# Moving the dense half of layer 1 and some of the next tile's transposes in among the interaction products

A Trainium2 kernel in raw Bass, reviewed for correctness before it was run.

## The reference

~~~python
import numpy as np
import jax
import jax.numpy as jnp
def _softmax(x, axis=-1):
    return jax.nn.softmax(x, axis=axis)
def _gelu(x):
    return jax.nn.gelu(x, approximate=True)
def _silu(x):
    return jax.nn.silu(x)
def _sigmoid(x):
    return jax.nn.sigmoid(x)
def _layernorm(x, axis=-1, eps=1e-05):
    m = jnp.mean(x, axis=axis, keepdims=True)
    v = jnp.var(x, axis=axis, keepdims=True)
    return (x - m) / jnp.sqrt(v + eps)
def _scatter_add(tgt, idx, src, axis=0):
    return tgt.at[idx].add(src)
def _segment_sum(src, seg, n):
    return jax.ops.segment_sum(src, seg, n)
kernel_name = 'mk_dlrm_tower_d1_rec_r8_2b502e'
def setup_inputs(seed: int=0):
    np.random.seed(seed)
    _w = jnp.asarray
    def _rec_inputs():
        import jax
        import jax.numpy as jnp
        _tk = jax.random.key(seed)
        ids = jnp.stack([jax.random.randint(jax.random.fold_in(_tk, 200 + f), (512,), 0, v, jnp.int32) for f, v in enumerate([12500, 12500, 1000, 125000, 1250, 12500, 1250, 12500, 1250, 12500, 1000, 12500, 1000, 1000, 1250, 1000, 1000, 12500, 1250, 12500, 1250, 1250, 1250, 1250, 1000, 1000])], axis=1)
        tbl_0 = 0.05 * jax.random.normal(jax.random.fold_in(_tk, 500 + 0), (12500, 128), jnp.float32)
        tbl_1 = 0.05 * jax.random.normal(jax.random.fold_in(_tk, 500 + 1), (12500, 128), jnp.float32)
        tbl_2 = 0.05 * jax.random.normal(jax.random.fold_in(_tk, 500 + 2), (1000, 128), jnp.float32)
        tbl_3 = 0.05 * jax.random.normal(jax.random.fold_in(_tk, 500 + 3), (125000, 128), jnp.float32)
        tbl_4 = 0.05 * jax.random.normal(jax.random.fold_in(_tk, 500 + 4), (1250, 128), jnp.float32)
        tbl_5 = 0.05 * jax.random.normal(jax.random.fold_in(_tk, 500 + 5), (12500, 128), jnp.float32)
        tbl_6 = 0.05 * jax.random.normal(jax.random.fold_in(_tk, 500 + 6), (1250, 128), jnp.float32)
        tbl_7 = 0.05 * jax.random.normal(jax.random.fold_in(_tk, 500 + 7), (12500, 128), jnp.float32)
        tbl_8 = 0.05 * jax.random.normal(jax.random.fold_in(_tk, 500 + 8), (1250, 128), jnp.float32)
        tbl_9 = 0.05 * jax.random.normal(jax.random.fold_in(_tk, 500 + 9), (12500, 128), jnp.float32)
        tbl_10 = 0.05 * jax.random.normal(jax.random.fold_in(_tk, 500 + 10), (1000, 128), jnp.float32)
        tbl_11 = 0.05 * jax.random.normal(jax.random.fold_in(_tk, 500 + 11), (12500, 128), jnp.float32)
        tbl_12 = 0.05 * jax.random.normal(jax.random.fold_in(_tk, 500 + 12), (1000, 128), jnp.float32)
        tbl_13 = 0.05 * jax.random.normal(jax.random.fold_in(_tk, 500 + 13), (1000, 128), jnp.float32)
        tbl_14 = 0.05 * jax.random.normal(jax.random.fold_in(_tk, 500 + 14), (1250, 128), jnp.float32)
        tbl_15 = 0.05 * jax.random.normal(jax.random.fold_in(_tk, 500 + 15), (1000, 128), jnp.float32)
        tbl_16 = 0.05 * jax.random.normal(jax.random.fold_in(_tk, 500 + 16), (1000, 128), jnp.float32)
        tbl_17 = 0.05 * jax.random.normal(jax.random.fold_in(_tk, 500 + 17), (12500, 128), jnp.float32)
        tbl_18 = 0.05 * jax.random.normal(jax.random.fold_in(_tk, 500 + 18), (1250, 128), jnp.float32)
        tbl_19 = 0.05 * jax.random.normal(jax.random.fold_in(_tk, 500 + 19), (12500, 128), jnp.float32)
        tbl_20 = 0.05 * jax.random.normal(jax.random.fold_in(_tk, 500 + 20), (1250, 128), jnp.float32)
        tbl_21 = 0.05 * jax.random.normal(jax.random.fold_in(_tk, 500 + 21), (1250, 128), jnp.float32)
        tbl_22 = 0.05 * jax.random.normal(jax.random.fold_in(_tk, 500 + 22), (1250, 128), jnp.float32)
        tbl_23 = 0.05 * jax.random.normal(jax.random.fold_in(_tk, 500 + 23), (1250, 128), jnp.float32)
        tbl_24 = 0.05 * jax.random.normal(jax.random.fold_in(_tk, 500 + 24), (1000, 128), jnp.float32)
        tbl_25 = 0.05 * jax.random.normal(jax.random.fold_in(_tk, 500 + 25), (1000, 128), jnp.float32)
        _rk = jax.random.fold_in(_tk, 7)
        r_dense_features = -0.000520686 + 1.00062 * jax.random.normal(jax.random.fold_in(_rk, 101), (512, 128), jnp.float32)
        W_top1 = 0.0405887 * jax.random.normal(jax.random.fold_in(_tk, 801), (607, 512), jnp.float32)
        W_top2 = 0.0441942 * jax.random.normal(jax.random.fold_in(_tk, 802), (512, 256), jnp.float32)
        W_top3 = 0.0625 * jax.random.normal(jax.random.fold_in(_tk, 803), (256, 1), jnp.float32)
        b_top1 = jnp.zeros((512,), jnp.float32)
        b_top2 = jnp.zeros((256,), jnp.float32)
        return (r_dense_features, ids, tbl_0, tbl_1, tbl_2, tbl_3, tbl_4, tbl_5, tbl_6, tbl_7, tbl_8, tbl_9, tbl_10, tbl_11, tbl_12, tbl_13, tbl_14, tbl_15, tbl_16, tbl_17, tbl_18, tbl_19, tbl_20, tbl_21, tbl_22, tbl_23, tbl_24, tbl_25, W_top1, b_top1, W_top2, b_top2, W_top3)
    r_dense_features, ids, tbl_0, tbl_1, tbl_2, tbl_3, tbl_4, tbl_5, tbl_6, tbl_7, tbl_8, tbl_9, tbl_10, tbl_11, tbl_12, tbl_13, tbl_14, tbl_15, tbl_16, tbl_17, tbl_18, tbl_19, tbl_20, tbl_21, tbl_22, tbl_23, tbl_24, tbl_25, W_top1, b_top1, W_top2, b_top2, W_top3 = _rec_inputs()
    def _L0_rec_setup():
        import jax, jax.numpy as jnp
        import numpy as np
        F = 26
        key = jax.random.key(seed)
        k1, k2 = jax.random.split(key)
        B, D = (2048, 128)
        dense_features = jax.random.normal(k1, (B, D), dtype=jnp.float32)
        sparse_features = jax.random.normal(k2, (B, F, D), dtype=jnp.float32)
        return {'dense_features': dense_features, 'sparse_features': sparse_features}
    _L0_rec_all = _L0_rec_setup()
    _L0_rec_in = {k: v for k, v in _L0_rec_all.items() if k in ()}
    del _L0_rec_all
    return {'r_dense_features': r_dense_features, 'ids': ids, 'tbl_0': tbl_0, 'tbl_1': tbl_1, 'tbl_2': tbl_2, 'tbl_3': tbl_3, 'tbl_4': tbl_4, 'tbl_5': tbl_5, 'tbl_6': tbl_6, 'tbl_7': tbl_7, 'tbl_8': tbl_8, 'tbl_9': tbl_9, 'tbl_10': tbl_10, 'tbl_11': tbl_11, 'tbl_12': tbl_12, 'tbl_13': tbl_13, 'tbl_14': tbl_14, 'tbl_15': tbl_15, 'tbl_16': tbl_16, 'tbl_17': tbl_17, 'tbl_18': tbl_18, 'tbl_19': tbl_19, 'tbl_20': tbl_20, 'tbl_21': tbl_21, 'tbl_22': tbl_22, 'tbl_23': tbl_23, 'tbl_24': tbl_24, 'tbl_25': tbl_25, 'W_top1': W_top1, 'b_top1': b_top1, 'W_top2': W_top2, 'b_top2': b_top2, 'W_top3': W_top3}
def reference(r_dense_features, ids, tbl_0, tbl_1, tbl_2, tbl_3, tbl_4, tbl_5, tbl_6, tbl_7, tbl_8, tbl_9, tbl_10, tbl_11, tbl_12, tbl_13, tbl_14, tbl_15, tbl_16, tbl_17, tbl_18, tbl_19, tbl_20, tbl_21, tbl_22, tbl_23, tbl_24, tbl_25, W_top1, b_top1, W_top2, b_top2, W_top3):
    import jax
    import jax.numpy as jnp
    def _L0_rec_ref(dense_features, sparse_features):
        import jax, jax.numpy as jnp
        import numpy as np
        F = 26
        B, D = dense_features.shape
        combined = jnp.concatenate((dense_features[:, None, :], sparse_features), axis=1)
        interactions = jnp.einsum('bfd,bgd->bfg', combined, combined)
        iu, ju = jnp.triu_indices(F + 1, k=1)
        interactions_flat = interactions[:, iu, ju]
        return jnp.concatenate((dense_features, interactions_flat), axis=1)
    e = jnp.stack([tbl_0[ids[:, 0]], tbl_1[ids[:, 1]], tbl_2[ids[:, 2]], tbl_3[ids[:, 3]], tbl_4[ids[:, 4]], tbl_5[ids[:, 5]], tbl_6[ids[:, 6]], tbl_7[ids[:, 7]], tbl_8[ids[:, 8]], tbl_9[ids[:, 9]], tbl_10[ids[:, 10]], tbl_11[ids[:, 11]], tbl_12[ids[:, 12]], tbl_13[ids[:, 13]], tbl_14[ids[:, 14]], tbl_15[ids[:, 15]], tbl_16[ids[:, 16]], tbl_17[ids[:, 17]], tbl_18[ids[:, 18]], tbl_19[ids[:, 19]], tbl_20[ids[:, 20]], tbl_21[ids[:, 21]], tbl_22[ids[:, 22]], tbl_23[ids[:, 23]], tbl_24[ids[:, 24]], tbl_25[ids[:, 25]]], axis=1)
    z = _L0_rec_ref(r_dense_features, e)
    z = z.reshape(z.shape[0], -1)
    h = jnp.concatenate([z, r_dense_features], axis=1)
    h = jnp.maximum(h @ W_top1 + b_top1, 0.0)
    h = jnp.maximum(h @ W_top2 + b_top2, 0.0)
    y = h @ W_top3
    return y
_drawn_inputs = setup_inputs
def setup_inputs(seed=0):
    import zlib
    import numpy as np
    out = dict(_drawn_inputs(seed))
    spreads = {'b_top1': (0.0, 0.1), 'b_top2': (0.0, 0.1)}
    factors = {}
    for name, (base, spread) in spreads.items():
        noise = np.random.default_rng([zlib.crc32(name.encode()), seed]).standard_normal(out[name].shape)
        drawn = base * np.exp(spread * noise) if base else spread * noise
        out[name] = jnp.asarray(drawn.astype(out[name].dtype))
    for name, factor in factors.items():
        out[name] = (out[name] * factor).astype(out[name].dtype)
    return out
~~~

## The kernel before

This version passed the check below.

~~~python
from contextlib import ExitStack
import numpy as np
import concourse.bass as bass
from concourse import mybir
F32 = mybir.dt.float32
F16 = mybir.dt.float16
BF16 = mybir.dt.bfloat16
I32 = mybir.dt.int32
ALU = mybir.AluOpType
ACT = mybir.ActivationFunctionType
P = 128
BATCH = 512
D = 128
TABLES = 26
SLOTS = TABLES + 1
SLOT_PITCH = 32
HID1, HID2 = 512, 256
TILES = BATCH // P
RESIDENT = 6
GATHERED = TABLES - RESIDENT
GROUP = 4
LOAD_GROUPS = [range(f, min(f + GROUP, GATHERED)) for f in range(0, GATHERED, GROUP)]
NG = len(LOAD_GROUPS)
ROWS_PER_PART = 8
MAX_RESIDENT_ROWS = 2048
KEPT = 3
QUADS = 4
MATMULS = P // QUADS
HALF = (SLOTS - 1) // 2
ROW_PITCH = 40
K_ROWS = 9
K_PAIRS = K_ROWS * HALF
K_TILES = SLOTS // K_ROWS
AFTER_DENSE, AFTER_PAIRS, AFTER_LAYER1, AFTER_LAYER2 = range(4)
FILL = [[[0], [1], [2], [3, 4]]] * (TILES - 2) + [[[0], [1], [2], []]]
LOOKUPS = [(0, 0, 4, 0), (1, 0, 4, 1), (2, 0, 4, 0), (3, 0, 3, 1), (4, 0, 3, 0), (5, 0, 2, 1),
           (5, 2, 3, 1), (3, 3, 4, 1), (4, 3, 4, 0), (5, 3, 4, 1)]
EARLY_GROUPS = {2: [0, 1, 2, 3], 3: [4]}
AT_END = {0: 6, 1: 7}
BEFORE_GROUP = {3: 8, 4: 9}
WARM_UP = 9
B1, B2, W3, ROW_ID = 0, HID1 // P, HID1 // P + HID2 // P, HID1 // P + 2 * (HID2 // P)
N_COLS = ROW_ID + ROWS_PER_PART
def build(nc, dense_t, ids, resident_ids, resident, gathered, w1_pairs, w1_dense, w2, columns, out):
    part_rows = resident[0].shape[0] // ROWS_PER_PART
    assert all(t.shape[0] == part_rows * ROWS_PER_PART <= MAX_RESIDENT_ROWS for t in resident)
    assert part_rows <= P
    with ExitStack() as ctx:
        def sb(name, shape, dt=F32):
            return ctx.enter_context(nc.sbuf_tensor(name, shape, dt))
        def sem(name):
            return ctx.enter_context(nc.semaphore(name))
        ids_sb = sb("ids_sb", [P, TILES, GATHERED], I32)
        emb = sb("emb", [P, 2, GATHERED, D])
        ident = sb("ident", [P, P])
        table = sb("table", [part_rows, RESIDENT, ROWS_PER_PART * D])
        rest = sb("rest", [part_rows, KEPT, ROWS_PER_PART * D])
        low = sb("low", [part_rows, KEPT, ROWS_PER_PART, D], BF16)
        ids_i = sb("ids_i", [part_rows, RESIDENT, BATCH], I32)
        ids_h = sb("ids_h", [part_rows, 2, BATCH], F16)
        mask = sb("mask", [part_rows, KEPT, ROWS_PER_PART, BATCH], BF16)
        known = sb("known", [D, 1 + RESIDENT, BATCH])
        xT = sb("xT", [D, 2, MATMULS, QUADS, SLOT_PITCH])
        inter_s = sb("inter_s", [P, SLOTS * (ROW_PITCH + 1) + 1])
        pairs_s = sb("pairs_s", [P, K_TILES, K_PAIRS])
        pairs = sb("pairs", [P, K_TILES, P])
        w1p_sb = sb("w1p_sb", [P, K_TILES, HID1])
        w1d_sb = sb("w1d_sb", [P, 2, HID1])
        w1_sum = sb("w1_sum", [P, HID1])
        w2_sb = sb("w2_sb", [P, HID1 // P, HID2])
        col_sb = sb("col_sb", [P, N_COLS])
        h1 = sb("h1", [P, HID1 // P, P])
        h2 = sb("h2", [P, HID2 // P, P])
        first = sb("first", [1, 2])
        y_row = sb("y_row", [1, BATCH])
        prod = ctx.enter_context(nc.psum_tensor("prod", [P, MATMULS, SLOT_PITCH], F32))
        half_bank = [prod[:, h * MATMULS // 2:(h + 1) * MATMULS // 2, :].rearrange("p j g -> p (j g)")
                     for h in range(2)]
        bank = [ctx.enter_context(nc.psum_tensor(f"bank{i}", [P, 512], F32)) for i in range(6)]
        t_bank = [bank[3], bank[4], bank[5], bank[0], bank[1]]
        pt_bank = [bank[2], half_bank[0], half_bank[1]]
        l1_bank = [bank[0], bank[1]]
        l2_bank = half_bank
        y_bank = bank[2]
        s_ids = sem("s_ids")
        s_idb = [sem(f"s_idb{r}") for r in range(RESIDENT)]
        s_table = [sem(f"s_table{r}") for r in range(RESIDENT)]
        s_dense = sem("s_dense")
        s_w1p = sem("s_w1p")
        s_w1d = sem("s_w1d")
        s_w2 = sem("s_w2")
        s_col = sem("s_col")
        s_gather = [[sem(f"s_gather{b}_{g}") for g in range(NG)] for b in range(2)]
        s_first = sem("s_first")
        s_zero = sem("s_zero")
        s_ident = sem("s_ident")
        s_pad = sem("s_pad")
        s_w1sum = sem("s_w1sum")
        s_idh = sem("s_idh")
        s_mask = sem("s_mask")
        s_rest = sem("s_rest")
        s_low = sem("s_low")
        s_look = sem("s_look")
        s_known = sem("s_known")
        s_tr = sem("s_tr")
        s_pack = [sem(f"s_pack{g}") for g in range(NG)]
        s_pack_end = sem("s_pack_end")
        s_pack_known = sem("s_pack_known")
        s_prod = sem("s_prod")
        s_blk = sem("s_blk")
        s_wrap = sem("s_wrap")
        s_pick_dve = sem("s_pick_dve")
        s_pick_act = sem("s_pick_act")
        s_ptr = sem("s_ptr")
        s_pair_dve = sem("s_pair_dve")
        s_pair_act = sem("s_pair_act")
        s_l1 = sem("s_l1")
        s_h1_act = sem("s_h1_act")
        s_h1_dve = sem("s_h1_dve")
        s_l2 = sem("s_l2")
        s_h2_act = sem("s_h2_act")
        s_h2_dve = sem("s_h2_dve")
        s_l3 = sem("s_l3")
        s_y = sem("s_y")
        s_out = sem("s_out")
        blocks = inter_s[:, 0:SLOTS * ROW_PITCH].rearrange("s (g f) -> s g f", f=ROW_PITCH)
        def upper_halves(words):
            return words.bitcast(BF16).rearrange("p (k d two) -> p k d two", k=ROWS_PER_PART, two=2)[:, :, :, 1]
        def by_row(words):
            return words.rearrange("p (k d) -> p k d", k=ROWS_PER_PART)
        def partners(k):
            first = (ROW_PITCH + 1) * K_ROWS * k + 1
            rows = inter_s[:, first:first + K_ROWS * (ROW_PITCH + 1)]
            return rows.rearrange("s (g f) -> s g f", g=K_ROWS)[:, :, 0:HALF]
        def picked(k):
            return pairs_s[:, k, :].rearrange("s (g f) -> s g f", g=K_ROWS)
        def slots(t, first, n):
            return xT[:, t % 2, :, :, first:first + n].rearrange("d j q f -> d q j f")
        def pack(t, g, half=None):
            n = len(LOAD_GROUPS[g])
            js = slice(0, MATMULS) if half is None else slice(half * MATMULS // 2, (half + 1) * MATMULS // 2)
            return (slots(t, 1 + RESIDENT + LOAD_GROUPS[g].start, n)[:, :, js, :],
                    t_bank[g][:, 0:n * P].rearrange("d (f q j) -> d q j f", f=n, q=QUADS)[:, :, js, :])
        def look_dst(n):
            _, first, end, b = LOOKUPS[n]
            return half_bank[b][:, 0:(end - first) * P]
        def lookups_for(t):
            return max(n + 1 for n, (_, first, end, _) in enumerate(LOOKUPS) if first <= t < end)
        def lookups_before(t):
            return RESIDENT + sum(t > u for u in AT_END) + (len(BEFORE_GROUP) if t == TILES - 1 else 0)
        block = ctx.enter_context(nc.Block())
        @block.sync
        def _(sp):
            sp.dma_start(ids_sb[:], ids.rearrange("(t s) f -> s t f", s=P)).then_inc(s_ids, 16)
            for r in range(RESIDENT):
                if r >= 1:
                    sp.dma_start(ids_i[:, r, :], resident_ids[r].partition_broadcast(part_rows)).then_inc(s_idb[r], 16)
                sp.dma_start(table[:, r, :], resident[r].rearrange("(p k) d -> p (k d)", k=ROWS_PER_PART)
                             ).then_inc(s_table[r], 16)
            sp.dma_start(known[:, 0, :], dense_t).then_inc(s_dense, 16)
            sp.dma_start(w1d_sb[:], w1_dense.rearrange("(c p) n -> p c n", p=P)).then_inc(s_w1d, 16)
            sp.dma_start(w1p_sb[0:K_PAIRS], w1_pairs.rearrange("(k p) n -> p k n", p=K_PAIRS)).then_inc(s_w1p, 16)
            sp.dma_start(w2_sb[:], w2.rearrange("(c p) n -> p c n", p=P)).then_inc(s_w2, 16)
            sp.wait_ge(s_y, TILES)
            sp.dma_start(out.rearrange("b o -> o b"), y_row[:]).then_inc(s_out, 16)
            sp.wait_ge(s_out, 16)
        @block.gpsimd
        def _(pool):
            nc.gpsimd.memset(ident[:], 0.0).then_inc(s_zero, 1)
            pool.wait_ge(s_zero, 1)
            nc.gpsimd.affine_select(out=ident[:], in_=ident[:], compare_op=ALU.not_equal, fill=1.0, base=0,
                                    pattern=[[-1, P]], channel_multiplier=1).then_inc(s_ident, 1)
            for b in range(2):
                nc.gpsimd.memset(xT[:, b, :, :, SLOTS:SLOT_PITCH], 0.0).then_inc(s_pad, 1)
            pool.wait_ge(s_ids, 16)
            for t in range(TILES):
                for g in range(NG):
                    if t >= 2:
                        pool.wait_ge(s_tr, NG * (t - 2) + g + 1)
                    for f in LOAD_GROUPS[g]:
                        nc.gpsimd.indirect_dma_start(
                            out=emb[:, t % 2, f, :], out_offset=None, in_=gathered[f],
                            in_offset=bass.IndirectOffsetOnAxis(ap=ids_sb[:, t, f:f + 1], axis=0),
                        ).then_inc(s_gather[t % 2][g], 16)
        @block.tensor
        def _(pe):
            def look_up(n):
                r, first, end, b = LOOKUPS[n]
                samples = slice(first * P, end * P)
                before = [m for m in range(n) if LOOKUPS[m][3] == b]
                if before:
                    pe.wait_ge(s_known, before[-1] + 1)
                pe.wait_ge(s_table[r], 16)
                for part in range(3):
                    if part == 1:
                        pe.wait_ge(s_rest, r + 1)
                    if part == 2:
                        pe.wait_ge(s_low, r + 1)
                    src = [upper_halves(table[:, r, :]), upper_halves(rest[:, r % KEPT, :]), low[:, r % KEPT]][part]
                    for k in range(ROWS_PER_PART):
                        if part == 0:
                            pe.wait_ge(s_mask, r * ROWS_PER_PART + k + 1)
                        mm = nc.tensor.matmul(look_dst(n), src[:, k, :], mask[:, r % KEPT, k, samples],
                                              start=(part == 0 and k == 0),
                                              stop=(part == 2 and k == ROWS_PER_PART - 1))
                mm.then_inc(s_look, 1)
            def turn(t, g):
                if t >= 1 and g in (3, 4):
                    pe.wait_ge((s_h1_act, s_h1_dve)[g - 3], t)
                pe.wait_ge(s_gather[t % 2][g], (t // 2 + 1) * 16 * len(LOAD_GROUPS[g]))
                for i, f in enumerate(LOAD_GROUPS[g]):
                    mm = nc.tensor.transpose(t_bank[g][:, i * P:(i + 1) * P],
                                             emb[:, t % 2, f, :], ident[:])
                mm.then_inc(s_tr, 1)
            def fill(t, place):
                for g in FILL[t][place] if t + 1 < TILES else ():
                    turn(t + 1, g)
            def interact(t):
                pe.wait_ge(s_pad, 2)
                pe.wait_ge(s_pack_known, t + 2)
                for g in range(NG):
                    pe.wait_ge(s_pack[g], t + 1)
                for i in range(MATMULS):
                    if i == MATMULS // 2:
                        pe.wait_ge(s_pack_end, t + 1)
                        pe.wait_ge(s_known, lookups_before(t))
                    for q in range(QUADS):
                        x = xT[:, t % 2, i, q, :]
                        mm = nc.tensor.matmul(prod[SLOT_PITCH * q:SLOT_PITCH * (q + 1), i, 0:SLOTS],
                                              x, x[:, 0:SLOTS], start=True, stop=True)
                mm.then_inc(s_prod, 1)
            def mlp(t):
                pe.wait_ge(s_w1sum, 1)
                pe.wait_ge(s_w1p, 16)
                def layer1(n, weights, x, last):
                    return nc.tensor.matmul(l1_bank[n // 2][:, (n % 2) * P:(n % 2 + 1) * P],
                                            weights[:, n * P:(n + 1) * P], x,
                                            start=(weights is w1_sum and n % 2 == 0), stop=last,
                                            skip_group_check=True)
                for n in range(HID1 // P):
                    layer1(n, w1_sum, known[:, 0, t * P:(t + 1) * P], False)
                fill(t, AFTER_DENSE)
                for k in range(K_TILES):
                    if k == K_TILES - 1:
                        pe.wait_ge(s_pick_dve, t + 1)
                    else:
                        pe.wait_ge(s_pick_act, t * 2 + k + 1)
                    if k == 0 and t >= 1:
                        pe.wait_ge(s_y, t)
                    nc.tensor.transpose(pt_bank[k][0:K_PAIRS, 0:P], pairs_s[:, k, :], ident[:]).then_inc(s_ptr, 1)
                    if k == 0:
                        fill(t, AFTER_PAIRS)
                pe.wait_ge(s_pair_act, t * 2 + 1)
                for n in range(HID1 // P):
                    layer1(n, w1p_sb[0:K_PAIRS, 0, :], pairs[0:K_PAIRS, 0, :], False)
                for n in range(HID1 // P):
                    for k in range(1, K_TILES):
                        if n == 0 and k == 1:
                            pe.wait_ge(s_pair_act, t * 2 + 2)
                        elif n == 0:
                            pe.wait_ge(s_pair_dve, t + 1)
                        mm = layer1(n, w1p_sb[0:K_PAIRS, k, :], pairs[0:K_PAIRS, k, :], k == K_TILES - 1)
                    if n % 2:
                        mm.then_inc(s_l1, 1)
                fill(t, AFTER_LAYER1)
                pe.wait_ge(s_w2, 16)
                for half in range(2):
                    pe.wait_ge((s_h1_act, s_h1_dve)[half], t + 1)
                    for m in range(HID2 // P):
                        for c in (2 * half, 2 * half + 1):
                            mm = nc.tensor.matmul(l2_bank[m][:, 0:P], w2_sb[:, c, m * P:(m + 1) * P], h1[:, c, :],
                                                  start=(c == 0), stop=(c == HID1 // P - 1))
                        if half == 1:
                            mm.then_inc(s_l2, 1)
                fill(t, AFTER_LAYER2)
                for m in range(HID2 // P):
                    pe.wait_ge((s_h2_act, s_h2_dve)[m], t + 1)
                    mm = nc.tensor.matmul(y_bank[0:1, 0:P], col_sb[:, W3 + m:W3 + m + 1], h2[:, m, :],
                                          start=(m == 0), stop=(m == HID2 // P - 1))
                mm.then_inc(s_l3, 1)
            pe.wait_ge(s_ident, 1)
            for _ in range(WARM_UP):
                nc.tensor.matmul(half_bank[1][:, 0:P], ident[:], ident[:], start=True, stop=True)
            for r in range(RESIDENT):
                look_up(r)
                for g in EARLY_GROUPS.get(r, ()):
                    turn(0, g)
            for t in range(TILES):
                interact(t)
                mlp(t)
                if t + 2 == TILES:
                    for g in range(3, NG):
                        look_up(BEFORE_GROUP[g])
                        turn(t + 1, g)
                elif t + 1 < TILES:
                    look_up(AT_END[t])
        @block.vector
        def _(dve):
            def pack_group(t, g):
                dve.wait_ge(s_tr, t * NG + g + 1)
                if t >= 2:
                    dve.wait_ge(s_prod, t - 1)
                if g < NG - 1:
                    nc.vector.tensor_copy(*pack(t, g)).then_inc(s_pack[g], 1)
                else:
                    nc.vector.tensor_copy(*pack(t, g, 0)).then_inc(s_pack[g], 1)
                    nc.vector.tensor_copy(*pack(t, g, 1)).then_inc(s_pack_end, 1)
            def fill(t, place):
                for g in FILL[t][place] if t + 1 < TILES else ():
                    if g % 2 == 0:
                        pack_group(t + 1, g)
            nc.vector.memset(first[:], 0.0).then_inc(s_first, 1)
            dve.wait_ge(s_col, 16)
            for r in range(RESIDENT):
                dve.wait_ge(s_idh, r + 1)
                if r >= KEPT:
                    dve.wait_ge(s_look, r - KEPT + 1)
                for k in range(ROWS_PER_PART):
                    nc.vector.tensor_scalar(mask[:, r % KEPT, k, :], ids_h[:, r % 2, :],
                                            col_sb[0:part_rows, ROW_ID + k:ROW_ID + k + 1], None,
                                            ALU.is_equal).then_inc(s_mask, 1)
                dve.wait_ge(s_table[r], 16)
                nc.vector.tensor_tensor(by_row(rest[:, r % KEPT, :]), by_row(table[:, r, :]),
                                        upper_halves(table[:, r, :]), ALU.subtract).then_inc(s_rest, 1)
                dve.wait_ge(s_rest, r + 1)
                nc.vector.tensor_tensor(low[:, r % KEPT], by_row(rest[:, r % KEPT, :]),
                                        upper_halves(rest[:, r % KEPT, :]), ALU.subtract).then_inc(s_low, 1)
            dve.wait_ge(s_w1d, 16)
            nc.vector.tensor_tensor(w1_sum[:], w1d_sb[:, 0, :], w1d_sb[:, 1, :], ALU.add).then_inc(s_w1sum, 1)
            for t in range(TILES):
                dve.wait_ge(s_prod, t + 1)
                if t >= 1:
                    dve.wait_ge(s_pick_act, t * 2)
                for rows in (slice(0, K_ROWS), slice(K_ROWS, SLOTS)):
                    nc.vector.transpose(blocks[:, rows, 0:MATMULS],
                                        prod[:, :, rows].rearrange("p j g -> p g j")).then_inc(s_blk, 1)
                dve.wait_ge(s_blk, 2 * t + 2)
                nc.vector.tensor_copy(blocks[:, SLOTS - HALF:SLOTS, SLOTS:SLOTS + HALF],
                                      blocks[:, SLOTS - HALF:SLOTS, 0:HALF]).then_inc(s_wrap, 1)
                dve.wait_ge(s_wrap, t + 1)
                nc.vector.tensor_copy(picked(2), partners(2)).then_inc(s_pick_dve, 1)
                fill(t, AFTER_DENSE)
                dve.wait_ge(s_ptr, t * K_TILES + 3)
                nc.vector.tensor_copy(pairs[0:K_PAIRS, 2, :], pt_bank[2][0:K_PAIRS, 0:P]).then_inc(s_pair_dve, 1)
                dve.wait_ge(s_l1, t * 2 + 2)
                for n in (2, 3):
                    last = nc.vector.tensor_scalar(h1[:, n, :], l1_bank[1][:, (n - 2) * P:(n - 1) * P],
                                                   col_sb[:, B1 + n:B1 + n + 1], 0.0, ALU.add, ALU.max)
                last.then_inc(s_h1_dve, 1)
                fill(t, AFTER_LAYER1)
                dve.wait_ge(s_l2, t * 2 + 2)
                nc.vector.tensor_scalar(h2[:, 1, :], l2_bank[1][:, 0:P], col_sb[:, B2 + 1:B2 + 2], 0.0,
                                        ALU.add, ALU.max).then_inc(s_h2_dve, 1)
                fill(t, AFTER_LAYER2)
                if t + 2 == TILES:
                    pack_group(t + 1, NG - 1)
        @block.scalar
        def _(act):
            def pack_group(t, g):
                act.wait_ge(s_tr, t * NG + g + 1)
                if t >= 2:
                    act.wait_ge(s_prod, t - 1)
                nc.scalar.copy(*pack(t, g)).then_inc(s_pack[g], 1)
            def fill(t, place):
                for g in FILL[t][place] if t + 1 < TILES else ():
                    if g % 2 == 1:
                        pack_group(t + 1, g)
            def pack_known(t, n):
                act.wait_ge(s_known, RESIDENT - 1 if t == 0 else lookups_for(t))
                if t >= 2:
                    act.wait_ge(s_prod, t - 1)
                nc.scalar.copy(slots(t, 0, n),
                               known[:, 0:n, t * P:(t + 1) * P].rearrange("d f (q j) -> d q j f", q=QUADS)
                               ).then_inc(s_pack_known, 1)
            def keep(n):
                r, first, end, _ = LOOKUPS[n]
                act.wait_ge(s_look, n + 1)
                nc.scalar.copy(known[:, 1 + r, first * P:end * P], look_dst(n)).then_inc(s_known, 1)
            act.dma_start(ids_i[:, 0, :], resident_ids[0].partition_broadcast(part_rows)).then_inc(s_idb[0], 16)
            act.dma_start(col_sb[:], columns).then_inc(s_col, 16)
            act.wait_ge(s_first, 1)
            nc.scalar.activation(first[0:1, 1:2], first[0:1, 0:1], ACT.Relu)
            for r in range(RESIDENT):
                act.wait_ge(s_idb[r], 16)
                if r >= 2:
                    act.wait_ge(s_mask, (r - 1) * ROWS_PER_PART)
                nc.scalar.copy(ids_h[:, r % 2, :], ids_i[:, r, :]).then_inc(s_idh, 1)
                if 2 <= r < RESIDENT - 1:
                    keep(r - 2)
            for r in range(RESIDENT - 3, RESIDENT - 1):
                for g in EARLY_GROUPS.get(r - 1, ()):
                    act.wait_ge(s_tr, g + 1)
                    nc.scalar.copy(*pack(0, g, 0 if g == NG - 1 else None)).then_inc(s_pack[g], 1)
                    if g == NG - 1:
                        nc.scalar.copy(*pack(0, g, 1)).then_inc(s_pack_end, 1)
                keep(r)
            act.wait_ge(s_dense, 16)
            pack_known(0, RESIDENT)
            act.wait_ge(s_look, RESIDENT)
            nc.scalar.copy(slots(0, RESIDENT, 1), look_dst(RESIDENT - 1)[:, 0:P].rearrange(
                "d (f q j) -> d q j f", f=1, q=QUADS)).then_inc(s_pack_known, 1)
            keep(RESIDENT - 1)
            for t in range(TILES):
                for k in (0, 1):
                    if k == 0:
                        act.wait_ge(s_blk, 2 * t + 1)
                    else:
                        act.wait_ge(s_wrap, t + 1)
                    nc.scalar.copy(picked(k), partners(k)).then_inc(s_pick_act, 1)
                    act.wait_ge(s_ptr, t * K_TILES + k + 1)
                    nc.scalar.copy(pairs[0:K_PAIRS, k, :], pt_bank[k][0:K_PAIRS, 0:P]).then_inc(s_pair_act, 1)
                fill(t, AFTER_PAIRS)
                act.wait_ge(s_l1, t * 2 + 1)
                for n in (0, 1):
                    last = nc.scalar.activation(h1[:, n, :], l1_bank[0][:, n * P:(n + 1) * P], ACT.Relu,
                                                bias=col_sb[:, B1 + n:B1 + n + 1])
                last.then_inc(s_h1_act, 1)
                if t + 2 < TILES:
                    pack_known(t + 1, 1 + RESIDENT)
                act.wait_ge(s_l2, t * 2 + 1)
                nc.scalar.activation(h2[:, 0, :], l2_bank[0][:, 0:P], ACT.Relu,
                                     bias=col_sb[:, B2:B2 + 1]).then_inc(s_h2_act, 1)
                fill(t, AFTER_LAYER2)
                act.wait_ge(s_l3, t + 1)
                nc.scalar.copy(y_row[0:1, t * P:(t + 1) * P], y_bank[0:1, 0:P]).then_inc(s_y, 1)
                if t + 2 == TILES:
                    keep(BEFORE_GROUP[3])
                    pack_group(t + 1, 3)
                    keep(BEFORE_GROUP[4])
                    pack_known(t + 1, 1 + RESIDENT)
                elif t + 1 < TILES:
                    keep(AT_END[t])
def kernel(**inputs):
    import concourse.bacc as bacc
    from concourse.bass_utils import run_bass_kernel_spmd
    tables = [np.asarray(inputs[f"tbl_{f}"]) for f in range(TABLES)]
    by_size = sorted(range(TABLES), key=lambda f: tables[f].shape[0])
    small = sorted(by_size[:RESIDENT])
    large = sorted(by_size[RESIDENT:])
    feature = [0] + [f + 1 for f in small + large]
    row_of = {}
    for a in range(SLOTS):
        for b in range(a + 1, SLOTS):
            row_of[a, b] = D + len(row_of)
    order = []
    for g in range(SLOTS):
        for k in range(1, HALF + 1):
            a, b = feature[g], feature[(g + k) % SLOTS]
            order.append(row_of[min(a, b), max(a, b)])
    w1 = np.asarray(inputs["W_top1"])
    last = w1.shape[0] - D
    ids = np.asarray(inputs["ids"])
    columns = [np.asarray(inputs[name]).reshape(-1, P).T for name in ("b_top1", "b_top2", "W_top3")]
    row_id = np.arange(P * ROWS_PER_PART, dtype=np.float32).reshape(P, ROWS_PER_PART)
    arrays = {
        "dense_t": np.asarray(inputs["r_dense_features"]).T,
        "ids": ids[:, large],
        "resident_ids": ids[:, small].T,
        **{f"tbl_{f}": tables[f] for f in range(TABLES)},
        "w1_pairs": w1[order],
        "w1_dense": np.concatenate([w1[:D], w1[last:]]),
        "w2": inputs["W_top2"],
        "columns": np.concatenate(columns + [row_id], axis=1),
    }
    nc = bacc.Bacc("TRN2", target_bir_lowering=False, num_devices=1)
    sent, aps = {}, {}
    for name, a in arrays.items():
        a = np.ascontiguousarray(a)
        sent[f"in_{name}"] = a
        aps[name] = nc.dram_tensor(f"in_{name}", a.shape, mybir.dt.from_np(a.dtype), kind="ExternalInput").ap()
    out = nc.dram_tensor("out_y", (BATCH, 1), F32, kind="ExternalOutput").ap()
    build(nc, aps["dense_t"], aps["ids"], aps["resident_ids"], [aps[f"tbl_{f}"] for f in small],
          [aps[f"tbl_{f}"] for f in large], aps["w1_pairs"], aps["w1_dense"], aps["w2"], aps["columns"], out)
    r = run_bass_kernel_spmd(nc, [sent], core_ids=[0])
    return r.results[0]["out_y"]
~~~

## The change

The dense part of layer 1 needs only `w1_sum` and `known`, so it does not have to wait until the interaction products end. The change issues its four matmuls and the next tile's first transpose group at three points inside the product loop (`BETWEEN = [8, 17, 25]`). That gives TensorE longer matmuls between the small products and starts the next tile's packing earlier. `FILL` gains a place, `AMONG_PRODUCTS`, and VectorE and ScalarE pick up the moved groups at matching points.

~~~diff
--- before.py
+++ after.py
@@ -30,10 +30,11 @@
 ROW_PITCH = 40
 K_ROWS = 9
 K_PAIRS = K_ROWS * HALF
 K_TILES = SLOTS // K_ROWS
-AFTER_DENSE, AFTER_PAIRS, AFTER_LAYER1, AFTER_LAYER2 = range(4)
-FILL = [[[0], [1], [2], [3, 4]]] * (TILES - 2) + [[[0], [1], [2], []]]
+AMONG_PRODUCTS, AFTER_DENSE, AFTER_PAIRS, AFTER_LAYER1, AFTER_LAYER2 = range(5)
+BETWEEN = [8, 17, 25]
+FILL = [[[0], [1], [], [2], [3, 4]]] * (TILES - 2) + [[[], [0], [1], [2], []]]
 LOOKUPS = [(0, 0, 4, 0), (1, 0, 4, 1), (2, 0, 4, 0), (3, 0, 3, 1), (4, 0, 3, 0), (5, 0, 2, 1),
            (5, 2, 3, 1), (3, 3, 4, 1), (4, 3, 4, 0), (5, 3, 4, 1)]
 EARLY_GROUPS = {2: [0, 1, 2, 3], 3: [4]}
 AT_END = {0: 6, 1: 7}
@@ -214,8 +215,20 @@
                 mm.then_inc(s_tr, 1)
             def fill(t, place):
                 for g in FILL[t][place] if t + 1 < TILES else ():
                     turn(t + 1, g)
+            def layer1(n, weights, x, last):
+                return nc.tensor.matmul(l1_bank[n // 2][:, (n % 2) * P:(n % 2 + 1) * P],
+                                        weights[:, n * P:(n + 1) * P], x,
+                                        start=(weights is w1_sum and n % 2 == 0), stop=last,
+                                        skip_group_check=True)
+            def between(t, place):
+                if place == 1:
+                    fill(t, AMONG_PRODUCTS)
+                pe.wait_ge(s_w1sum, 1)
+                for n in range(HID1 // P):
+                    if n % 2 == place // 2 and place != 1:
+                        layer1(n, w1_sum, known[:, 0, t * P:(t + 1) * P], False)
             def interact(t):
                 pe.wait_ge(s_pad, 2)
                 pe.wait_ge(s_pack_known, t + 2)
                 for g in range(NG):
@@ -223,23 +236,17 @@
                 for i in range(MATMULS):
                     if i == MATMULS // 2:
                         pe.wait_ge(s_pack_end, t + 1)
                         pe.wait_ge(s_known, lookups_before(t))
+                    if i in BETWEEN:
+                        between(t, BETWEEN.index(i))
                     for q in range(QUADS):
                         x = xT[:, t % 2, i, q, :]
                         mm = nc.tensor.matmul(prod[SLOT_PITCH * q:SLOT_PITCH * (q + 1), i, 0:SLOTS],
                                               x, x[:, 0:SLOTS], start=True, stop=True)
                 mm.then_inc(s_prod, 1)
             def mlp(t):
-                pe.wait_ge(s_w1sum, 1)
                 pe.wait_ge(s_w1p, 16)
-                def layer1(n, weights, x, last):
-                    return nc.tensor.matmul(l1_bank[n // 2][:, (n % 2) * P:(n % 2 + 1) * P],
-                                            weights[:, n * P:(n + 1) * P], x,
-                                            start=(weights is w1_sum and n % 2 == 0), stop=last,
-                                            skip_group_check=True)
-                for n in range(HID1 // P):
-                    layer1(n, w1_sum, known[:, 0, t * P:(t + 1) * P], False)
                 fill(t, AFTER_DENSE)
                 for k in range(K_TILES):
                     if k == K_TILES - 1:
                         pe.wait_ge(s_pick_dve, t + 1)
@@ -327,8 +334,9 @@
                                         upper_halves(rest[:, r % KEPT, :]), ALU.subtract).then_inc(s_low, 1)
             dve.wait_ge(s_w1d, 16)
             nc.vector.tensor_tensor(w1_sum[:], w1d_sb[:, 0, :], w1d_sb[:, 1, :], ALU.add).then_inc(s_w1sum, 1)
             for t in range(TILES):
+                fill(t, AMONG_PRODUCTS)
                 dve.wait_ge(s_prod, t + 1)
                 if t >= 1:
                     dve.wait_ge(s_pick_act, t * 2)
                 for rows in (slice(0, K_ROWS), slice(K_ROWS, SLOTS)):
@@ -400,8 +408,9 @@
             nc.scalar.copy(slots(0, RESIDENT, 1), look_dst(RESIDENT - 1)[:, 0:P].rearrange(
                 "d (f q j) -> d q j f", f=1, q=QUADS)).then_inc(s_pack_known, 1)
             keep(RESIDENT - 1)
             for t in range(TILES):
+                fill(t, AFTER_DENSE)
                 for k in (0, 1):
                     if k == 0:
                         act.wait_ge(s_blk, 2 * t + 1)
                     else:
~~~

## The check

The check is the build for the chip, then a run in the instruction-level simulator with its race detector on. The run must end, and the outputs must be finite and agree with the reference within bounds. The ways it can end:

A. it passes
B. a data race: two accesses to the same memory (SBUF, PSUM or DRAM) that nothing orders, a PSUM bank conflict among them
C. a semaphore race: a wait that different increments can meet, or an increment or clear that is not ordered with a wait and can change what the wait sees
D. deadlock or hang: instructions wait on each other for ever, whether the build finds the cycle, the simulator stops, or the run times out
E. NaN or inf turns up in an output or on the way
F. wrong values: finite, but they differ from the reference by more than the check allows
G. a read of memory that was never written or still holds another tile's data, or an access out of bounds
H. the build refuses the kernel: no space, an operand or instruction that the hardware rules do not allow, or a check of the builder such as low-precision accumulation
I. the chip stops the program with an error

## The review, before the run

**PSUM banks 0 and 1 (least trusted).** `t_bank` is `[bank[3], bank[4], bank[5], bank[0], bank[1]]` and `l1_bank` is `[bank[0], bank[1]]`. Layer 1 for tile t therefore overwrites the banks that held transposed groups 3 and 4 of the same tile.

Previously the dense matmuls came after the whole of `interact(t)`. By then PE had passed `s_pack[g] >= t + 1` for every group and also `s_pack_end >= t + 1`. Now they run inside the loop, so each must be checked against the wait ahead of it.

- Group 4 is packed in two halves. `pack(t, g, 0)` increments `s_pack[4]` and `pack(t, g, 1)` increments `s_pack_end`. Both read all four 128-column blocks of bank 1, each taking half of the j's.
- PE waits for `s_pack[4]` before i = 0, but for `s_pack_end` only at i = 16.
- `between(t, 0)` runs at i = 8. Its filter is `n % 2 == place // 2`, so place 0 takes n = 0 and n = 2, and place 2 takes n = 1 and n = 3.
- `layer1` writes `l1_bank[n // 2]`, so n = 2 writes `bank[1][:, 0:128]` at i = 8, with start set.

The second-half pack reads columns 16–31, 48–63, 80–95 and 112–127 of that same block. The only PE wait between `s_pack[4]` and this write is `s_w1sum`, which was met long before. `s_pack_known` comes from ScalarE and says nothing about VectorE's second copy.

Tile 0 is covered by accident. ScalarE does both halves there, and the `s_pack_known >= 2` increment comes later on the same engine.

For tiles 1, 2 and 3 VectorE packs group 4, and nothing orders `pack(t, 4, 1)` with PE's write. The copy is 256 elements per partition, a few hundred ns, while PE has 32 small products first. Values may well come out right on the simulator's timing, but the accesses are unordered and share a bank and quadrants. Choosing by `n // 2` would put bank 0 at i = 8 and bank 1 at i = 25, which is safe.

**Bank 0.** n = 0 at i = 8 follows `s_pack[3] >= t + 1`. Old layer 1 readers are covered by `s_h1_act` in `turn`. Safe.

**Accumulation bits.** n = 0 and n = 2 carry start and clear their banks. n = 1 and n = 3 at i = 25 find clear bits and overwrite. Nothing else writes banks 0 and 1 between them. Safe.

**Turn at i = 17.** Group 0 of t+1 goes to bank 3, whose reader `pack(t, 0)` was awaited by `s_pack[0]`. Group 1 goes to bank 4 after the loop and is covered by `s_pack[1]`. Safe.

**Counts on `s_tr`.** PE still turns groups 0, 1, 2, 3, 4 in order per tile. VectorE's `fill(0, AMONG_PRODUCTS)` waits for 6, and the sixth increment is `turn(1, 0)`. ScalarE's `fill(0, AFTER_DENSE)` waits for 7, and `turn(1, 1)` supplies it. For t = 2 the lists match the old ones and the new place is empty. Each group is packed exactly once.

**Deadlock.** VectorE blocks on `turn(t+1, 0)` before transposing the products. PE reaches that turn without needing anything further from VectorE: `s_w1sum` is earlier in VectorE's program and `s_pack_end` for tile t was issued in the previous trip, or for tile 0 by ScalarE before its loop. ScalarE blocks on `turn(t+1, 1)`, which PE issues before any pick wait. No cycle.

**xT reuse.** `pack_group` still waits `s_prod >= t - 1` for tiles 2 and up. Tile t+1 uses the other buffer. Safe.

**Dense operand.** `known[:, 0]` is loaded before ScalarE's `pack_known`, which PE awaits through `s_pack_known`. `keep` writes other rows. Safe.

**Indices and shapes.** `FILL[t]` is not evaluated for t = 3, and each place of `FILL` exists. Operands are unchanged, so there is nothing new for the build to refuse. The sums are the same as before.

Chances: A 6%, B 87%, C 1%, D 2%, E 0.5%, F 2%, G 1%, H 0.4%, I 0.1%.

Forecast: B

## The result

The version failed with a data race.

~~~text
PsumBankConflict: PSUM bank conflict (core 0): PE WRITE(bank1) and the earlier DVE READ(bank1) both use PSUM bank 3, partitions 0-31, and nothing orders them: the earlier instruction is DVE instruction #74 and engine PE is only synchronized with DVE instructions through #73. Two engines may not access one 2048-byte PSUM bank within the same 32-partition quadrant at the same time, reads included and whether or not their bytes overlap (here partitions 0-127 on DVE and 0-127 on PE): the bank is one single-ported RAM per partition and the hardware does not arbitrate. On trn2 the NEFF runs to completion and NRT reports TRAINIUM_NC_ERROR_TYPE_PSUM_COLLISION (NRT_EXEC_COMPLETED_WITH_ERR, code 1004), a colliding read can return corrupted data and a colliding Activation or DVE write is mostly dropped; measured for every pairing of a PE write, an Activation read or write and a DVE read or write in one block, clean across quadrants and across banks. Order the two with a semaphore wait, or put them on different banks. (neuron-cc's scheduler fences such pairs, in a pass concourse does not run; Tile serializes the accesses to each PSUM bank.)
Prior Instruction I-1641 : DVE TensorCopy out=[dt.float32@xT_set+6167:[[8192, 128], [32, 4], [128, 16], [1, 4]]] in=[dt.float32@bank1_set+16:[[512, 128], [32, 4], [1, 16], [128, 4]]]  update:S[s_pack_end]++1
Current Instruction I-867 :  PE Matmult out=[dt.float32@bank1_set:[[512, 128], [1, 128]]] in=[dt.float32@known_set+128:[[3584, 128], [1, 128]], dt.float32@w1_sum_set+256:[[512, 128], [1, 128]]] start_tensor_calc=True stop_tensor_calc=False tile_size=(128, 128) tile_position=(0, 0) 
~~~

## The repair

A later version passed the same check. Against the failing version:

~~~diff
--- before.py
+++ after.py
@@ -226,7 +226,7 @@
                     fill(t, AMONG_PRODUCTS)
                 pe.wait_ge(s_w1sum, 1)
                 for n in range(HID1 // P):
-                    if n % 2 == place // 2 and place != 1:
+                    if n // 2 == place // 2 and place != 1:
                         layer1(n, w1_sum, known[:, 0, t * P:(t + 1) * P], False)
             def interact(t):
                 pe.wait_ge(s_pad, 2)
~~~

## Why

**The fault.** In `between`, the filter `n % 2 == place // 2` decides which dense matmuls go at which point. At place 0 (i = 8) it picks n = 0 and n = 2. `layer1` writes `l1_bank[n // 2]`, so n = 2 goes to `bank[1]`.

That bank is also `t_bank[4]`, which holds transposed group 4 of the same tile until it is packed. `pack_group` reads it in two copies. The first increments `s_pack[4]` and the second increments `s_pack_end`. `interact` waits for `s_pack[g]` before its loop but reaches `pe.wait_ge(s_pack_end, t + 1)` only at i = 16. Where VectorE packs group 4, the write at i = 8 therefore has nothing ordering it after the second copy.

**Reading the message.** The matmul's operands are `known_set+128` and `w1_sum_set+256`. The first is the dense row at sample 128, which is tile 1; the second is column 256, which is n = 2. Its output is `bank1_set` at offset 0 with `start_tensor_calc=True`.

The VectorE copy reads `bank1_set+16`, that is from j = 16, and writes `xT_set+6167`. That offset is 4096 (buffer 1) + 16·128 + slot 23. It updates `s_pack_end`, so it is `pack(1, 4, 1)`.

The numbers #74 and #73 agree, counting compute instructions on VectorE from one:
- the memset is 1;
- six resident tables of ten instructions reach 61;
- `w1_sum` is 62;
- trip 0 then issues group 0's pack (63), two transposes (64, 65), the wrap copy (66), the pick (67) and the pair copy (68);
- next come two `h1` (69, 70), group 2's pack (71), `h2` (72), and group 4's two halves (73, 74).

`s_pack[4]` synchronizes PE through #73, and #74 is the copy left out. `prod` takes two banks and `bank0` the third, so `bank1` is PSUM bank 3, as reported.

Tile 0 escapes because ScalarE packs both halves there, ahead of the second `s_pack_known` increment on the same engine, and PE waits for that. By the code, tiles 2 and 3 have the same hole, since VectorE packs their group 4 too. The report ends at the first case.

The earlier version issued the dense matmuls in `mlp`, after `interact` had passed the `s_pack_end` wait.

**The repair.** The one changed line uses `n // 2 == place // 2`. At i = 8 PE now issues n = 0 and n = 1, both into bank 0, whose reader was awaited through `s_pack[3]`. At i = 25 it issues n = 2 and n = 3 into bank 1, after the wait at i = 16. That wait's increment rides on the reading copy itself, so the bank is free before PE writes it. The race is cured, and no check is silenced.

Accumulation is still sound. In each bank the even n carries the start and the odd n follows at once on other columns whose bits are clear.

The new `FILL` lists, `AMONG_PRODUCTS`, the turn at i = 17 and the two new `fill` calls are untouched by the repair. They are present in the version that passed, so they are not the cause.

**Not settled.** The report says nothing orders the two accesses. It does not say that they overlapped in time or that any value was wrong. Moving the `s_pack_end` wait ahead of i = 8 should also order them, at some cost in overlap; not run.

## On a chip

Yes, if the two accesses meet in time: the Trainium skill's page "PSUM — Partial Sum Buffer" states that a TensorE write and a VectorE read in one bank and quadrant raise `PSUM_COLLISION`, and that the colliding read mostly gets wrong data. By the code, a copy that ran after the matmul would also pack layer 1 partial sums into `xT` in place of embeddings. How often the timing would allow either is not shown.

## The review in hindsight

The review was right, and named the exact pair. The deciding step was to set the two increments of group 4 against the two PE waits: "PE waits for `s_pack[4]` before i = 0, but for `s_pack_end` only at i = 16." It then put the filter's actual values of n into `l1_bank[n // 2]`, which gave a bank 1 write at i = 8.

It also explained why tile 0 is covered, which fits the report naming tile 1. Its suggestion to choose by `n // 2` is the line the repair changed. The remark that values may come out right was marked as uncertain, and the run does not decide it.

Its clearances of the `s_tr` counts and the deadlock are consistent with the later pass, which kept that code. The pass does not test its clearance of the accumulation bits in the failing order, because the repair changed which dense matmuls go at which point.

## What to carry to other kernels

When work moves earlier in an engine's program, list every wait it used to stand behind and check which of them now come later. Where one buffer is drained in two pieces with two semaphores, the first semaphore does not free the buffer for a new writer. With PSUM, check by bank and quadrant and not by columns alone: note which bank each moved matmul writes, and check that the first write to each bank waits for every earlier reader of that bank.
